# A change to a kernel

A Trainium2 kernel in raw Bass. Each change is traced through the code before it is run; then its result is given, and at the end why.

## The inputs

From the reference program:

~~~python
kernel_name = 'mk_xattn_seq_d4_seqx_r4_14c2b4'
~~~

The reference program's inputs, by name, type and shape:

~~~text
x: float32 [8, 256, 512]
ctx_2048: float32 [8, 256, 512]
mask_BxS2_ik0: int32 [8, 256]
L0_xattn_ln1_w: float32 [512]
L0_xattn_ln1_b: float32 [512]
L0_xattn_ln2_w: float32 [512]
L0_xattn_ln2_b: float32 [512]
L0_xattn_maa_x: float32 [512]
L0_xattn_maa_w1: float32 [512, 160]
L0_xattn_maa_w2: float32 [5, 32, 512]
L0_xattn_maa_stack: float32 [1, 5, 512]
L0_xattn_time_decay: float32 [512]
L0_xattn_td_w1: float32 [512, 64]
L0_xattn_td_w2: float32 [64, 512]
L0_xattn_u: float32 [32, 16, 1]
L0_xattn_Wr: float32 [512, 512]
L0_xattn_Wk: float32 [512, 512]
L0_xattn_Wv: float32 [512, 512]
L0_xattn_Wg: float32 [512, 512]
L0_xattn_Wo: float32 [512, 512]
L0_xattn_gn_w: float32 [512]
L0_xattn_gn_b: float32 [512]
L0_xattn_ffn_maa_k: float32 [512]
L0_xattn_ffn_maa_r: float32 [512]
L0_xattn_Wfk: float32 [512, 512]
L0_xattn_Wfr: float32 [512, 512]
L0_xattn_Wfv: float32 [512, 512]
L1_xattn_q_w: float32 [512, 512]
L1_xattn_q_b: float32 [512]
L1_xattn_kv_w: float32 [512, 1024]
L1_xattn_kv_b: float32 [1024]
L1_xattn_out_w: float32 [512, 512]
L1_xattn_out_b: float32 [512]
L1_xattn_postnorm_w: float32 [512]
L1_xattn_mlp_w1: float32 [512, 2048]
L1_xattn_mlp_b1: float32 [2048]
L1_xattn_mlp_w2: float32 [2048, 512]
L1_xattn_mlp_b2: float32 [512]
L2_xattn_ln1_w: float32 [512]
L2_xattn_ln1_b: float32 [512]
L2_xattn_ln2_w: float32 [512]
L2_xattn_ln2_b: float32 [512]
L2_xattn_maa_x: float32 [512]
L2_xattn_maa_w1: float32 [512, 160]
L2_xattn_maa_w2: float32 [5, 32, 512]
L2_xattn_maa_stack: float32 [5, 512]
L2_xattn_time_decay: float32 [512]
L2_xattn_decay_w1: float32 [512, 64]
L2_xattn_decay_w2: float32 [64, 512]
L2_xattn_faaaa: float32 [32, 16]
L2_xattn_Wr: float32 [512, 512]
L2_xattn_Wk: float32 [512, 512]
L2_xattn_Wv: float32 [512, 512]
L2_xattn_Wg: float32 [512, 512]
L2_xattn_Wo: float32 [512, 512]
L2_xattn_gn_w: float32 [512]
L2_xattn_gn_b: float32 [512]
L2_xattn_ffn_maa_k: float32 [512]
L2_xattn_ffn_maa_r: float32 [512]
L2_xattn_ffn_Wk: float32 [512, 512]
L2_xattn_ffn_Wr: float32 [512, 512]
L2_xattn_ffn_Wv: float32 [512, 512]
L3_xattn_w_q: float32 [512, 512]
L3_xattn_w_k: float32 [512, 512]
L3_xattn_w_v: float32 [512, 512]
L3_xattn_w_o: float32 [512, 512]
L3_xattn_alpha: float32 []
~~~

## The kernel

This version passes the check below. Parts that the changes do not touch are left out, as marked.

~~~python
import numpy as np
from contextlib import ExitStack
import concourse.bass as bass
from concourse import mybir
F32 = mybir.dt.float32
F32R = mybir.dt.float32r
I32 = mybir.dt.int32
ALU = mybir.AluOpType
ACT = mybir.ActivationFunctionType
AX = mybir.AxisListType.X
P = 128
E = 512
NC = E // P
B = 8
T = 256
TT = T // P
S = 16
HT = P // S
DM = 32
DD = 64
NG = 16
EPS = 1e-5
# ... lines 23 to 31 stand in the diff
    if not (isinstance(value, int) and value <= 0):
        eng.wait_ge(sem, value)
# ... lines 34 to 68 stand in the diff
    with ExitStack() as ctx:
        def sb(name, shape, dt=F32):
            return ctx.enter_context(nc.sbuf_tensor(tag + name, shape, dt))
        wr, wk, wv, wg, wo = (sb(n, [P, NC, E]) for n in ("wr", "wk", "wv", "wg", "wo"))
        wfk, wfr, wfv = (sb(n, [P, NC, E]) for n in ("wfk", "wfr", "wfv"))
        w1 = sb("w1", [P, NC, 5 * DM])
        w2 = sb("w2", [P, E])
        w2g = sb("w2g", [P, E])
        td1 = sb("td1", [P, NC, DD])
        td2 = sb("td2", [P, E])
        par = sb("par", [P, NPAR, NC])
        decay = [sb(f"decay{i}", [P, NC, T + 1]) for i in range(2)]
        kT = [sb(f"kT{i}", [P, NC, T]) for i in range(2)]
        rT = [sb(f"rT{i}", [P, NC, T]) for i in range(2)]
        vhi = [sb(f"vhi{i}", [P, NC, T], F32R) for i in range(2)]
# ... lines 84 to 103 stand in the diff
        hrs = small[:, 256:320]
        coef = small[:, 320:384]
        nhalf = k["nhalf"]
        def cm(x):
            return x[:, :].rearrange("p (c t) -> p c t", c=NC)
        def tm(x):
            return x[:, :].rearrange("p (s e) -> p s e", s=TT)
        D, V, O = k["D"], k["V"], k["O"]
        dcm = [d[:, :, :].rearrange("p b (c t) -> p (b c) t", t=T) for d in D]
        s = sems
        xs = x_src.rearrange("b (s p) e -> b p s e", p=P)
        xd = x_dst.rearrange("b (s p) e -> b p s e", p=P)
# ... lines 116 to 120 left out
        with nc.Block() as block:
            @block.sync
            def _(sp):
                for dst, name in ((w1, "w1"), (td1, "td1"), (wk, "Wk"), (wv, "Wv"), (wr, "Wr"), (wg, "Wg"),
                                  (wo, "Wo"), (wfr, "Wfr"), (wfk, "Wfk"), (wfv, "Wfv")):
                    sp.dma_start(dst[:, :, :], w[name].rearrange("(c p) n -> p c n", p=P)).then_inc(s["weights"], 16)
                sp.dma_start(w2[:, :], w["w2"][0:P, :]).then_inc(s["weights"], 16)
                sp.wait_ge(s["zeros"], up_to(layer, 7, 2))
                sp.dma_start(w2g[0:DM, :], w["w2"][P:P + DM, :]).then_inc(s["weights"], 16)
                sp.dma_start(td2[0:DD, :], w["td2"]).then_inc(s["weights"], 16)
                sp.dma_start(par[:, :, :], w["par"]).then_inc(s["weights"], 16)
# ... lines 132 to 145 stand in the diff
                pipeline(sp, layer, body)
            @block.tensor
            def _(pe):
                pe.wait_ge(s["weights"], up_to(layer, 16 * 14, 16 * 14))
                pe.wait_ge(s["zeros"], up_to(layer, 7, 7))
                def free(st, j):
                    wait(pe, s[f"free{j % 2}"], st.fills_before(j))
                    return job_of(st, j)
                def transposes_cm(dst, src):
                    for c in range(NC):
                        for tt in range(TT):
                            m = pe.transpose(dst[:, c, tt * P:(tt + 1) * P], src[:, tt, c * P:(c + 1) * P], ident[:, :])
                    return m
                def transposes_tm(dst, src):
                    for tt in range(TT):
                        for c in range(NC):
                            m = pe.transpose(dst[:, tt, c * P:(c + 1) * P], src[:, c, tt * P:(tt + 1) * P], ident[:, :])
                    return m
                def product_cm(dst, wt, x):
                    for o in range(NC):
                        for c in range(NC):
                            m = pe.matmul(dst[:, o, :], wt[:, c, o * P:(o + 1) * P], x[:, c, :],
                                          start=(c == 0), stop=(c == NC - 1))
                    return m
                def product_tm(dst, wt, x):
                    for tt in range(TT):
                        for c in range(NC):
                            m = pe.matmul(dst[:, tt, :], x[:, c, tt * P:(tt + 1) * P], wt[:, c, :],
                                          start=(c == 0), stop=(c == NC - 1))
                    return m
                def dense(st, j):
# ... lines 177 to 226 stand in the diff
                            m = pe.matmul(dc[:, o, :], td2[:, o * P:(o + 1) * P], td[:, :], start=True, stop=True)
                    elif j == A_CF:
                        pe.wait_ge(s["ruk"], up_to(st.na, 4, 4))
# ... lines 230 to 239 stand in the diff
                    for half in range(2):
                        n = 2 * g + half
                        if n >= 2:
                            pe.wait_ge(s["kv"], up_to(st.nb, 2 * NG, n - 1))
# ... lines 244 to 259 left out
                def body(st):
                    if st.wkv:
                        spread_v(st, 0)
                    for g in range(NG):
                        if st.wkv and g >= 1:
# ... lines 265 to 276 stand in the diff
            def _(act):
                act.wait_ge(s["weights"], up_to(layer, 16 * 14, 16 * 14))
                act.wait_ge(s["zeros"], up_to(layer, 7, 7))
                def dense(st, j):
                    dt_, dc = job_of(st, j)
                    q = st.parity
                    def made():
                        act.wait_ge(s["dense"], st.job(j))
# ... lines 285 to 322 stand in the diff
                        act.activation(kT[1 - q][:, :, :], dc, ACT.Copy).then_inc(fr, 1)
                    elif j == A_PR:
                        made()
                        act.activation(rT[1 - q][:, :, :], dc, ACT.Copy).then_inc(fr, 1)
                    elif j == A_PD1:
                        made()
                        act.activation(td[0:DD, :], dt_[0:DD, 0, 0:T], ACT.Tanh).then_inc(s["tanh_d"], 1)
                        act.wait_ge(s["tanh_d"], up_to(st.na, 1, 1))
                        act.nop().then_inc(fr, 1)
# ... lines 332 to 353 stand in the diff
                        if c >= 1:
# ... lines 355 to 368 stand in the diff
                            wkv(st, g)
# ... lines 370 to 383 stand in the diff
            @block.gpsimd
            def _(pool):
                pool.memset(w2g[:, :], 0.0).then_inc(s["zeros"], 1)
                pool.memset(td2[:, :], 0.0).then_inc(s["zeros"], 1)
# ... lines 388 to 392 left out
                def inverse_root(ssem, var, tmp, out, n, scale):
                    pool.tensor_scalar(tmp, var, scale, EPS, ALU.mult, ALU.add).then_inc(ssem, 1)
                    pool.wait_ge(ssem, up_to(n, 2, 1))
                    pool.tensor_tensor(out, tmp, nhalf[:, 0:tmp.shape[1]], ALU.pow).then_inc(ssem, 1)
                def dense(st, j):
                    q = st.parity
                    if j == C_OT:
# ... lines 400 to 422 stand in the diff
                        c = g // 4
                        pool.wait_ge(s["scanned"], up_to(st.nb, NG, g + 1))
                        pool.tensor_tensor(state[g % 2][:, :, :], state[g % 2][:, :, :],
                                           rT[st.parity][:, c:c + 1, :].broadcast_to([P, 4, T]),
                                           ALU.mult).then_inc(s["rs_pool"], 1)
                def body(st):
                    for g in range(NG):
# ... lines 430 to 436 stand in the diff
                    if st.ahead:
                        pool.wait_ge(s["v_low"], up_to(st.na, 1, 1))
# ... lines 439 to 450 stand in the diff
                        wait_apart(dve, s, s["stats" + which], up_to(n, 2, tt + 1))
                        dve.bn_aggr(mv[:, tt, :], stats[:, tt, :]).then_inc(s["moments" + which], 1)
# ... lines 453 to 540 stand in the diff
                        made()
# ... lines 542 to 557 stand in the diff
                    dve.wait_ge(s["s0_in"], up_to(st.nb, NG, g + 1))
                    dve.wait_ge(s["wrep"], up_to(st.nb, NC, c + 1))
                    if g >= 2:
# ... lines 561 to 567 stand in the diff
                        dve.tensor_tensor(state[g % 2][:, :, :], state[g % 2][:, :, :],
                                          rT[st.parity][:, c:c + 1, :].broadcast_to([P, 4, T]),
                                          ALU.mult).then_inc(s["rs"], 1)
                def body(st):
# ... lines 572 to 596 stand in the diff
    mine = [i for i in range(NG) if i not in ON_POOL]
    return up_to(st.nb, len(mine), mine.index(g) + 1)
NH = 16
DH = 32
KEYS = 2 * T
KT = KEYS // P
F = 2048
NF = F // P
# ... lines 605 to 609 left out
def latent_layer(nc, k, s, w, ctx_dram, mask, x_src, x_dst):
    ident, nhalf = k["ident"], k["nhalf"]
    with ExitStack() as ctx:
        def sb(name, shape, dt=F32):
            return ctx.enter_context(nc.sbuf_tensor("l_" + name, shape, dt))
        wq, wk, wv, wo = (sb(n, [P, NC, E]) for n in ("wq", "wk", "wv", "wo"))
        w1 = sb("w1", [P, NC, F])
        w2 = sb("w2", [P, NF, E])
        par = sb("par", [P, 4 * NC + NF])
# ... lines 619 to 631 left out
        small = sb("small", [P, 256])
# ... lines 633 to 638 left out
        rstd = small[:, 136:138]
        invT = sb("invT", [NH, T])
        D, V, O = k["D"], k["V"], k["O"]
# ... lines 642 to 650 left out
        xs = x_src.rearrange("b (s p) e -> b p s e", p=P)
        xd = x_dst.rearrange("b (s p) e -> b p s e", p=P)
        def made_value(n, j):
            return up_to(n, NJ_L, j + 1)
        def fills_before(n, j):
            return up_to(n, NJ_L // 2, j // 2)
# ... lines 657 to 659 left out
        with nc.Block() as block:
# ... lines 661 to 677 left out
            def _(pe):
                pe.wait_ge(s["l_weights"], 16 * 10)
                pe.wait_ge(s["l_zeros"], 2)
                def batch(n):
                    def free(j):
# ... lines 683 to 689 left out
                    def transposes_cm(dst, src):
                        for c in range(NC):
                            for tt in range(TT):
                                m = pe.transpose(dst[:, c, tt * P:(tt + 1) * P], src[:, tt, c * P:(c + 1) * P],
                                                 ident[:, :])
                        return m
                    def product_tm(dst, wt, x, n_in):
                        for tt in range(TT):
                            for c in range(n_in):
                                m = pe.matmul(dst[:, tt, :], x[:, c, tt * P:(tt + 1) * P], wt[:, c, :],
                                              start=(c == 0), stop=(c == n_in - 1))
                        return m
# ... lines 702 to 741 left out
                    def turn(h):
# ... lines 743 to 804 left out
            def _(act):
                act.wait_ge(s["l_weights"], 16 * 10)
                def batch(n):
                    def made(j):
                        act.wait_ge(s["l_dense"], made_value(n, j))
                        return D[j % 2], dcm[j % 2]
# ... lines 811 to 825 left out
                    def exps(h):
                        act.wait_ge(s["l_neg"], up_to(n, NH, h + 1))
                        for tt in range(TT):
                            p_ = probs[h % 2][tt]
                            act.activation(p_[:, :], p_[:, :], ACT.Exp, bias=neg[:, TT * h + tt:TT * h + tt + 1],
                                           scale=1.0 / DH, accum_out=total[:, tt * NH + h:tt * NH + h + 1])\
# ... lines 832 to 896 left out
                    def made(j):
                        dve.wait_ge(s["l_dense"], made_value(n, j))
                        return D[j % 2], dcm[j % 2]
# ... lines 900 to 957 left out
def cross_layer(nc, k, s, w, ctx_dram, x_src, out):
    ident = k["ident"]
    scale = float(E) ** -0.5
    with ExitStack() as ctx:
        def sb(name, shape, dt=F32):
            return ctx.enter_context(nc.sbuf_tensor("x_" + name, shape, dt))
        wq, wk, wv, wo = (sb(n, [P, NC, E]) for n in ("wq", "wk", "wv", "wo"))
# ... lines 965 to 976 left out
        small = sb("small", [P, 32])
        top, neg, total, inv, gain = (small[:, 4 * i:4 * i + TT] for i in range(5))
        D = k["D"]
        dcm = [d[:, :, :].rearrange("p b (c t) -> p (b c) t", t=T) for d in D]
        cs = ctx_dram.rearrange("b (s p) e -> b p s e", p=P)
        xs = x_src.rearrange("b (s p) e -> b p s e", p=P)
# ... lines 983 to 985 left out
        def fills_before(n, j):
            return up_to(n, 4 - j % 2, j // 2 + 2)
# ... lines 988 to 1079 left out
                    def made(j):
                        act.wait_ge(s["x_dense"], made_value(n, j))
                        return D[j % 2], dcm[j % 2]
# ... lines 1083 to 1106 left out
                    def made(j):
                        dve.wait_ge(s["x_dense"], made_value(n, j))
                        return D[j % 2], dcm[j % 2]
# ... lines 1110 to 1139 left out
def four_layers(nc, t, out):
    scratch = [nc.dram_tensor(f"x_after_{i}", [B, T, E], F32, kind="Internal").ap() for i in range(3)]
    with ExitStack() as ctx:
        def sb(name, shape, dt=F32):
            return ctx.enter_context(nc.sbuf_tensor(name, shape, dt))
# ... lines 1145 to 1177 left out
    row = np.arange(P) % S
# ... lines 1179 to 1194 left out
        td1, td2, u, fk, fr, fv = (a[pre + n] for n in names)
# ... lines 1196 to 1224 left out
~~~

## The check

Each version is built for the chip and then run in the instruction-level simulator with its race detector on. The run must end, and the outputs must be finite and agree with the reference within bounds. A version can fail by a data race, a semaphore race, a deadlock, NaN or inf, wrong values, a read of memory that it has not written, or a refusal by the build. The simulator fills memory that was never written with NaN and refuses most reads of bytes that still belong to an earlier tile. The race detector takes semaphore waits and drains, with what follows from them, as order. Queue order serves between TensorE's matmuls and transposes, except in the row-tile case below; on another engine it does not order a compute instruction's write after an earlier compute instruction's read, whatever the distance. It also counts as data races, when nothing orders them, two engines on one PSUM bank and 32-partition quadrant, reads included; two matmuls from different row tiles of one tiling mode into one bank and quadrant; and two Pool instructions in which different Q7 cores both read or both write the same 16 partitions, the cores being counted from each operand's start partition. A wait on an engine's compute instruction covers its earlier compute instructions. Most reads of SBUF or PSUM bytes last written under another tensor's name are refused, padding included.

## Change 1, to the kernel above

~~~diff
--- before.py
+++ after.py
@@ -23,9 +23,15 @@
 (LN1W, LN1B, MAAX, MAAK, MAAW, MAAV, MAAR, MAAG, DECAY, BONUS,
  GNW, GNB, LN2W, LN2B, FMK, FMR) = range(16)
 NPAR = 16
-(C_OT, C_GNT, C_WO, C_XT, C_FR, C_FK, C_FV,
- A_XT, A_W1, A_XK, A_XW, A_PK, A_XV, A_PD1, A_XR, A_PD2, A_PV, A_XG, A_PR, A_PG, A_CF, A_VT) = range(22)
-NJ_C, NJ_A = 7, 15
+(C_OT, A_XK, A_XW, A_PK, C_GNT, A_XR, C_WO, A_PD1, A_XG, A_PD2, C_XT, A_PR, C_FR, A_XV, C_FK, A_PG,
+ C_FV, A_CF, A_PV, A_VT, F_XT, F_W1) = range(22)
+NJ = 22
+IN_C = (C_OT, C_GNT, C_WO, C_XT, C_FR, C_FK, C_FV)
+IN_F = (F_XT, F_W1)
+MIXES = {A_XK: (0, 0, F_XT), A_XW: (1, 1, F_W1), A_XR: (3, 2, A_PK), A_XG: (4, 3, A_PD1), A_XV: (2, 4, A_PR)}
+SLOTS = [[C_OT, A_XK, A_XW], [A_PK], [C_GNT, A_XR], [C_WO], [A_PD1, A_XG, A_PD2], [C_XT, A_PR], [C_FR],
+         [A_XV], [C_FK], [A_PG], [C_FV], [A_CF], [A_PV], [A_VT], [F_XT], [F_W1]]
+ON_POOL = (1, 3, 5, 7, 9, 11, 13)
 def up_to(n, per, k):
     return n * per + k
 def wait(eng, sem, value):
@@ -34,35 +40,35 @@
 def wait_apart(eng, s, sem, value):
     eng.wait_ge(sem, value)
     eng.nop().then_inc(s["parted"], 1)
+def in_step(t, j):
+    return 0 <= (t - 1 if j in IN_C else t + 2 if j in IN_F else t + 1) < B
 class Step:
     def __init__(self, layer, t, u=None):
         tt = t if u is None else u * 2 + t
-        self.t = tt
-        self.parity = t % 2
-        self.wkv = 0 <= t < B
-        self.ahead = t + 1 < B
-        self.behind = 1 <= t
-        self.nb = tt + B * layer
-        self.na = tt + (1 + B * layer)
-        self.nc = tt + (B * layer - 1)
-        behind = (tt - 1) if t >= 1 else 0
-        self.steps = tt + (1 + (B + 2) * layer)
-        ahead = tt + 1 if t < B else B
-        self.jobs = ahead * NJ_A + behind * NJ_C + B * layer * (NJ_A + NJ_C)
-        self.fills = [ahead * 7 + behind * 4 + B * layer * 11, ahead * 8 + behind * 3 + B * layer * 11]
+        self.first_t, self.t, self.parity = t, tt, t % 2
+        self.wkv, self.behind = 0 <= t < B, in_step(t, C_OT)
+        self.ahead, self.first = in_step(t, A_XK), in_step(t, F_XT)
+        self.nb, self.nc = tt + B * layer, tt + (B * layer - 1)
+        self.na, self.nf = tt + (B * layer + 1), tt + (B * layer + 2)
+        self.steps = tt + (2 + (B + 3) * layer)
+        made = [sum(in_step(i, j) for i in range(-2, t) for j in range(p, NJ, 2)) + B * layer * NJ // 2
+                for p in range(2)]
+        self.fills = [m if u is None else u * NJ + m for m in made]
+        self.jobs = sum(made) if u is None else u * (2 * NJ) + sum(made)
     def job(self, j):
-        return self.jobs + (j + 1 if self.behind else j + 1 - NJ_C)
+        return self.jobs + sum(in_step(self.first_t, i) for i in range(j + 1))
     def fills_before(self, j):
-        first = 0 if self.behind else NJ_C
-        return self.fills[j % 2] + sum(1 for i in range(first, j) if i % 2 == j % 2)
+        return self.fills[j % 2] + sum(in_step(self.first_t, i) for i in range(j % 2, j, 2))
+    def read(self, j):
+        return self.fills_before(j) + 1
 def pipeline(eng, layer, body):
-    body(Step(layer, -1))
-    body(Step(layer, 0))
-    with eng.Fori(0, (B - 2) // 2) as u:
+    for t in (-2, -1, 0):
+        body(Step(layer, t))
+    with eng.Fori(0, 2) as u:
         body(Step(layer, 1, u))
         body(Step(layer, 2, u))
-    body(Step(layer, B - 1))
-    body(Step(layer, B))
+    for t in (5, 6, 7, 8):
+        body(Step(layer, t))
 def rwkv_layer(nc, layer, k, sems, w, x_src, x_dst):
     ident, stT, s0, selr, red, head8 = k["ident"], k["stT"], k["s0"], k["selr"], k["red"], k["head8"]
     tag = f"r{layer}_"
@@ -84,20 +90,21 @@
         vlo = [sb(f"vlo{i}", [P, NC, T], F32R) for i in range(2)]
         gT = [sb(f"gT{i}", [P, NC, T]) for i in range(2)]
         uv = [sb(f"uv{i}", [P, TT, E]) for i in range(2)]
-        oP = [sb(f"oP{i}", [P, NC, T]) for i in range(2)]
+        oP = sb("oP", [P, NC, T])
         wrep = sb("wrep", [P, 4, T])
-        drive = [sb(f"drive{i}", [P, 4, T]) for i in range(2)]
+        drive = sb("drive", [P, 4, T])
         state = [sb(f"state{i}", [P, 4, T]) for i in range(2)]
-        t0, t1, t2, t3, t4 = (sb(f"t{i}", [P, 1024]) for i in range(5))
+        a0, sx, m0, m1 = (sb(n, [P, 1024]) for n in ("a0", "sx", "m0", "m1"))
         ext = sb("ext", [P, NC, T + 1])
+        c0, c1, xr = (sb(n, [P, 1024]) for n in ("c0", "c1", "xr"))
+        ext2 = sb("ext2", [P, NC, T + 1])
         th = sb("th", [P, 4, T])
         thg = sb("thg", [P, T])
         td = sb("td", [P, T])
-        small = sb("small", [P, 512])
-        stats = small[:, 0:12].rearrange("p (a b) -> p a b", a=2)
-        mv = small[:, 16:20].rearrange("p (a b) -> p a b", a=2)
-        vare = small[:, 24:26]
-        rstd = small[:, 28:30]
+        small = sb("small", [P, 384])
+        norms = {w: (small[:, o:o + 12].rearrange("p (a b) -> p a b", a=2),
+                     small[:, o + 16:o + 20].rearrange("p (a b) -> p a b", a=2),
+                     small[:, o + 24:o + 26], small[:, o + 28:o + 30]) for w, o in (("1", 0), ("2", 32))}
         hsum = small[:, 64:128]
         hvar = small[:, 128:192]
         hve = small[:, 192:256]
@@ -132,14 +139,14 @@
                 sp.wait_ge(s["weights"], up_to(layer, 16 * 14, 16 * 14))
                 def body(st):
                     if st.behind:
-                        sp.dma_start(tm(t1), xs[st.t - 1]).then_inc(s["x_residual"], 16)
+                        sp.dma_start(tm(xr), xs[st.t - 1]).then_inc(s["x_residual"], 16)
                         wait_apart(sp, s, s["x_new"], up_to(st.nc, 1, 1))
-                        sp.dma_start(xd[st.t - 1], tm(t1)).then_inc(s["x_stored"], 16)
-                    if st.ahead:
-                        if st.behind:
-                            wait_apart(sp, s, s["dense"], st.job(C_FV))
-                        sp.dma_start(tm(t0), xs[st.t + 1]).then_inc(s["x_loaded"], 16)
-                        sp.wait_ge(s["x_loaded"], up_to(st.na, 16, 16))
+                        sp.dma_start(xd[st.t - 1], tm(xr)).then_inc(s["x_stored"], 16)
+                    if st.first:
+                        if st.ahead:
+                            wait_apart(sp, s, s["dense"], st.job(A_CF))
+                        sp.dma_start(tm(a0), xs[st.t + 2]).then_inc(s["x_loaded"], 16)
+                        sp.wait_ge(s["x_loaded"], up_to(st.nf, 16, 16))
                     if st.behind:
                         sp.wait_ge(s["x_stored"], up_to(st.nc, 16, 16))
                     step_end(sp, st)
@@ -177,50 +184,50 @@
                     dt_, dc = free(st, j)
                     q = st.parity
                     if j == C_OT:
-                        m = transposes_tm(dt_, oP[1 - q])
+                        m = transposes_tm(dt_, oP)
                     elif j == C_GNT:
                         pe.wait_ge(s["gn_scaled"], up_to(st.nc, 1, 1))
-                        m = transposes_cm(dc, tm(t3))
+                        m = transposes_cm(dc, tm(c1))
                     elif j == C_WO:
                         pe.wait_ge(s["gated"], up_to(st.nc, 1, 1))
-                        m = product_tm(dt_, wo, cm(t4))
+                        m = product_tm(dt_, wo, cm(c0))
                     elif j == C_XT:
                         pe.wait_ge(s["normed2"], up_to(st.nc, 2, 2))
-                        m = transposes_cm(dc, tm(t3))
+                        m = transposes_cm(dc, tm(c1))
                     elif j == C_FR:
                         pe.wait_ge(s["mix2"], up_to(st.nc, 8, 4))
-                        m = product_tm(dt_, wfr, cm(t0))
+                        m = product_tm(dt_, wfr, cm(c1))
                     elif j == C_FK:
                         pe.wait_ge(s["mix2"], up_to(st.nc, 8, 8))
-                        m = product_cm(dc, wfk, cm(t4))
+                        m = product_cm(dc, wfk, cm(c1))
                     elif j == C_FV:
                         pe.wait_ge(s["kk"], up_to(st.nc, 1, 1))
-                        m = product_tm(dt_, wfv, cm(t0))
-                    elif j == A_XT:
-                        pe.wait_ge(s["normed1"], up_to(st.na, 2, 2))
-                        m = transposes_cm(dc, tm(t3))
-                    elif j == A_W1:
-                        pe.wait_ge(s["mix0"], up_to(st.na, 4, 4))
-                        for c in range(NC):
-                            pe.matmul(dt_[:, 0, 0:T], w1[:, c, 0:P], cm(t4)[:, c, :], start=(c == 0), stop=(c == NC - 1))
-                        for c in range(NC):
-                            m = pe.matmul(dt_[0:DM, 0, T:2 * T], w1[:, c, P:P + DM], cm(t4)[:, c, :],
+                        m = product_tm(dt_, wfv, cm(c1))
+                    elif j == F_XT:
+                        pe.wait_ge(s["normed1"], up_to(st.nf, 2, 2))
+                        m = transposes_cm(dc, tm(m0))
+                    elif j == F_W1:
+                        pe.wait_ge(s["mix0"], up_to(st.nf, 4, 4))
+                        for c in range(NC):
+                            pe.matmul(dt_[:, 0, 0:T], w1[:, c, 0:P], cm(m1)[:, c, :], start=(c == 0), stop=(c == NC - 1))
+                        for c in range(NC):
+                            m = pe.matmul(dt_[0:DM, 0, T:2 * T], w1[:, c, P:P + DM], cm(m1)[:, c, :],
                                           start=(c == 0), stop=(c == NC - 1))
-                    elif j in (A_XK, A_XW, A_XV, A_XR, A_XG):
-                        f = (A_XK, A_XW, A_XV, A_XR, A_XG).index(j)
+                    elif j in MIXES:
+                        f = MIXES[j][0]
                         pe.wait_ge(s["tanh1"], up_to(st.na, 5, 5))
                         for o in range(NC):
                             lhs = w2 if f < 4 else w2g
                             m = pe.matmul(dc[:, o, :], lhs[:, o * P:(o + 1) * P], th[:, f, :] if f < 4 else thg[:, :],
                                           start=True, stop=True)
                     elif j in (A_PK, A_PV, A_PR, A_PG):
-                        f = {A_PK: 0, A_PV: 2, A_PR: 3, A_PG: 4}[j]
-                        pe.wait_ge(s["mixed"], up_to(st.na, 5, f + 1))
-                        m = product_cm(dc, (wk, None, wv, wr, wg)[f], cm((t3, t4)[f % 2]))
+                        turn, wt = {A_PK: (0, wk), A_PR: (2, wr), A_PG: (3, wg), A_PV: (4, wv)}[j]
+                        pe.wait_ge(s["mixed"], up_to(st.na, 5, turn + 1))
+                        m = product_cm(dc, wt, cm((m0, m1)[turn % 2]))
                     elif j == A_PD1:
                         pe.wait_ge(s["mixed"], up_to(st.na, 5, 2))
                         for c in range(NC):
-                            m = pe.matmul(dt_[0:DD, 0, 0:T], td1[:, c, :], cm(t4)[:, c, :], start=(c == 0), stop=(c == NC - 1))
+                            m = pe.matmul(dt_[0:DD, 0, 0:T], td1[:, c, :], cm(m1)[:, c, :], start=(c == 0), stop=(c == NC - 1))
                     elif j == A_PD2:
                         pe.wait_ge(s["tanh_d"], up_to(st.na, 1, 1))
                         for o in range(NC):
@@ -230,10 +237,10 @@
                         for tt in range(TT):
                             for c in range(NC):
                                 m = pe.matmul(dt_[:, 0, (tt * NC + c) * HT:(tt * NC + c + 1) * HT],
-                                              cm(t2)[:, c, tt * P:(tt + 1) * P], head8[:, :], start=True, stop=True)
+                                              cm(a0)[:, c, tt * P:(tt + 1) * P], head8[:, :], start=True, stop=True)
                     elif j == A_VT:
                         pe.wait_ge(s["v"], up_to(st.na, 1, 1))
-                        m = transposes_tm(dt_, cm(t1))
+                        m = transposes_tm(dt_, cm(m1))
                     m.then_inc(s["dense"], 1)
                 def spread_v(st, g):
                     c, jg = g // 4, g % 4
@@ -265,12 +272,12 @@
                             spread_v(st, g)
                             reduce_heads(st, g - 1)
                         for j in SLOTS[g]:
-                            if st.behind if j < NJ_C else st.ahead:
+                            if in_step(st.first_t, j):
                                 dense(st, j)
                     if st.wkv:
                         reduce_heads(st, NG - 1)
                         pe.wait_ge(s["reduced"], up_to(st.nb, NG, NG))
-                    pe.wait_ge(s["dense"], st.job(A_VT if st.ahead else C_FV))
+                    pe.wait_ge(s["dense"], st.job(NJ - 1))
                     step_end(pe, st)
                 pipeline(pe, layer, body)
             @block.scalar
@@ -285,38 +292,40 @@
                     fr = s[f"free{j % 2}"]
                     if j == C_OT:
                         act.wait_ge(s["centred"], up_to(st.nc, 1, 1))
-                        act.activation(t2[:, :], t3[:, :], ACT.Square).then_inc(s["squared"], 1)
+                        act.activation(oP[:, :, :].rearrange("p c t -> p (c t)"), c1[:, :], ACT.Square)\
+                           .then_inc(s["squared"], 1)
                     elif j == C_GNT:
                         made()
                         for c in range(NC):
-                            m = act.activation(cm(t4)[:, c, :], dc[:, c, :], ACT.Identity,
+                            m = act.activation(cm(c0)[:, c, :], dc[:, c, :], ACT.Identity,
                                                bias=par[:, GNB, c:c + 1], scale=par[:, GNW, c:c + 1])
                         m.then_inc(fr, 1)
-                    elif j in (C_XT, A_XT):
-                        lw, lb, row, n = (LN2W, LN2B, 0, st.nc) if j == C_XT else (LN1W, LN1B, 1, st.na)
-                        batch = st.t - 1 if j == C_XT else st.t + 1
-                        made()
-                        act.activation(ext[:, :, 0:1], stT[:, bass.ds(batch, 1), row, :].rearrange("p a c -> p c a"),
+                    elif j in (C_XT, F_XT):
+                        dst, lw, lb, row, batch = ((ext2, LN2W, LN2B, 0, st.t - 1) if j == C_XT
+                                                   else (ext, LN1W, LN1B, 1, st.t + 2))
+                        made()
+                        act.activation(dst[:, :, 0:1], stT[:, bass.ds(batch, 1), row, :].rearrange("p a c -> p c a"),
                                        ACT.Copy)
                         for c in range(NC):
-                            m = act.activation(ext[:, c, 1:T + 1], dc[:, c, :], ACT.Identity,
+                            m = act.activation(dst[:, c, 1:T + 1], dc[:, c, :], ACT.Identity,
                                                bias=par[:, lb, c:c + 1], scale=par[:, lw, c:c + 1])
                         m.then_inc(fr, 1)
                     elif j == C_FR:
                         made()
-                        act.activation(tm(t3), dt_[:, :, :], ACT.Tanh, scale=0.5).then_inc(fr, 1)
+                        act.wait_ge(s["mix2"], up_to(st.nc, 8, 8))
+                        act.activation(tm(c0), dt_[:, :, :], ACT.Tanh, scale=0.5).then_inc(fr, 1)
                     elif j == C_FK:
                         made()
-                        act.activation(cm(t2), dc, ACT.Relu).then_inc(fr, 1)
-                        act.wait_ge(fr, st.fills_before(j) + 1)
-                        act.activation(t0[:, :], t2[:, :], ACT.Square).then_inc(s["kk"], 1)
-                    elif j == A_W1:
+                        act.activation(cm(c1), dc, ACT.Relu).then_inc(fr, 1)
+                        act.wait_ge(fr, st.read(j))
+                        act.activation(c1[:, :], c1[:, :], ACT.Square).then_inc(s["kk"], 1)
+                    elif j == F_W1:
                         made()
                         for f in range(4):
                             act.activation(th[f * DM:(f + 1) * DM, f, :], dt_[f * DM:(f + 1) * DM, 0, 0:T],
                                            ACT.Tanh).then_inc(s["tanh1"], 1)
                         act.activation(thg[0:DM, :], dt_[0:DM, 0, T:2 * T], ACT.Tanh).then_inc(s["tanh1"], 1)
-                        act.wait_ge(s["tanh1"], up_to(st.na, 5, 5))
+                        act.wait_ge(s["tanh1"], up_to(st.nf, 5, 5))
                         act.nop().then_inc(fr, 1)
                     elif j == A_PK:
                         made()
@@ -332,22 +341,20 @@
                     elif j == A_PD2:
                         made()
                         for c in range(NC):
-                            m = act.activation(cm(t0)[:, c, :], dc[:, c, :], ACT.Exp, bias=par[:, DECAY, c:c + 1])
+                            m = act.activation(cm(a0)[:, c, :], dc[:, c, :], ACT.Exp, bias=par[:, DECAY, c:c + 1])
                         m.then_inc(fr, 1)
-                        act.wait_ge(fr, st.fills_before(j) + 1)
-                        act.activation(decay[1 - q][:, :, 1:T + 1], cm(t0), ACT.Exp, scale=-1.0).then_inc(s["decay"], 1)
+                        act.wait_ge(fr, st.read(j))
+                        act.activation(decay[1 - q][:, :, 1:T + 1], cm(a0), ACT.Exp, scale=-1.0).then_inc(s["decay"], 1)
                     elif j == A_PV:
                         made()
-                        if st.behind:
-                            act.wait_ge(s["x_stored"], up_to(st.nc, 16, 16))
-                        act.activation(t1[:, :], D[j % 2][:, :, :].rearrange("p b n -> p (b n)"), ACT.Copy).then_inc(s["v"], 1)
+                        act.activation(cm(m1), dc, ACT.Copy).then_inc(s["v"], 1)
                         act.wait_ge(s["v"], up_to(st.na, 1, 1))
                         act.nop().then_inc(fr, 1)
-                        act.activation(vhi[1 - q][:, :, :], cm(t1), ACT.Copy).then_inc(s["v_high"], 1)
+                        act.activation(vhi[1 - q][:, :, :], cm(m1), ACT.Copy).then_inc(s["v_high"], 1)
                     elif j == A_PG:
                         made()
                         act.wait_ge(s["decay"], up_to(st.na, 1, 1))
-                        act.activation(cm(t0), dc, ACT.Tanh, scale=0.5).then_inc(s["g_tanh"], 1)
+                        act.activation(cm(a0), dc, ACT.Tanh, scale=0.5).then_inc(s["g_tanh"], 1)
                 def wkv(st, g):
                     c, jg = g // 4, g % 4
                     if jg == 0:
@@ -355,14 +362,16 @@
                             act.wait_ge(s["scanned"], up_to(st.nb, NG, 4 * c))
                         act.activation(wrep[:, :, :], decay[st.parity][:, c:c + 1, 0:T].broadcast_to([P, 4, T]),
                                        ACT.Copy).then_inc(s["wrep"], 1)
-                    if g >= 2:
-                        act.wait_ge(s["scanned"], up_to(st.nb, NG, g - 1))
-                    act.activation(drive[g % 2][:, :, 0:1],
+                    if g >= 1:
+                        act.wait_ge(s["scanned"], up_to(st.nb, NG, g))
+                    act.activation(drive[:, :, 0:1],
                                    s0[:, bass.ds(st.t, 1), c, jg:S:4].rearrange("p a j -> p j a"),
                                    ACT.Copy).then_inc(s["s0_in"], 1)
                 def read_o(st, c):
                     act.wait_ge(s["reduced"], up_to(st.nb, NG, 4 * c + 4))
-                    act.activation(oP[st.parity][:, c, :], O[c % 2][:, 0:T], ACT.Copy).then_inc(s["o_read"], 1)
+                    if st.behind and c == 0:
+                        act.wait_ge(s["hvar"], up_to(st.nc, 1, 1))
+                    act.activation(oP[:, c, :], O[c % 2][:, 0:T], ACT.Copy).then_inc(s["o_read"], 1)
                 def body(st):
                     for g in range(NG):
                         if st.wkv:
@@ -370,14 +379,16 @@
                             if g % 4 == 1 and g >= 4:
                                 read_o(st, g // 4 - 1)
                         for j in SLOTS[g]:
-                            if st.behind if j < NJ_C else st.ahead:
+                            if in_step(st.first_t, j):
                                 dense(st, j)
                     if st.wkv:
                         read_o(st, NC - 1)
                         act.wait_ge(s["o_read"], up_to(st.nb, NC, NC))
-                    elif st.ahead:
-                        act.wait_ge(s["g_tanh"], up_to(st.na, 1, 1))
-                    else:
+                    if st.first:
+                        act.wait_ge(s["tanh1"], up_to(st.nf, 5, 5))
+                    if st.ahead:
+                        act.wait_ge(s["v_high"], up_to(st.na, 1, 1))
+                    if st.behind:
                         act.wait_ge(s["kk"], up_to(st.nc, 1, 1))
                     step_end(act, st)
                 pipeline(act, layer, body)
@@ -400,23 +411,25 @@
                         wait_apart(pool, s, s["hvar"], up_to(st.nc, 1, 1))
                         inverse_root(s["hrs"], hvar, hve, hrs, st.nc, 1.0 / S)
                         pool.wait_ge(s["hrs"], up_to(st.nc, 2, 2))
-                        v = t3[:, :].rearrange("p (h j) -> p h j", j=S)
+                        v = c1[:, :].rearrange("p (h j) -> p h j", j=S)
                         pool.tensor_tensor(v, v, hrs.unsqueeze(2).broadcast_to([P, TT * NC * HT, S]),
                                            ALU.mult).then_inc(s["gn_scaled"], 1)
                     elif j == C_WO:
+                        _, mv, vare, rstd = norms["2"]
                         wait_apart(pool, s, s["moments2"], up_to(st.nc, 2, 2))
                         inverse_root(s["rstd2"], mv[:, :, 1], vare, rstd, st.nc, 1.0)
-                    elif j == A_XT:
-                        wait_apart(pool, s, s["moments1"], up_to(st.na, 2, 2))
-                        inverse_root(s["rstd1"], mv[:, :, 1], vare, rstd, st.na, 1.0)
-                    elif j in (A_XK, A_XW, A_XV, A_XR, A_XG):
-                        f = (A_XK, A_XW, A_XV, A_XR, A_XG).index(j)
-                        pool.wait_ge(s["shift_mixed"], up_to(st.na, 20, 4 * f + 4))
-                        m = cm((t3, t4)[f % 2])
+                    elif j == F_XT:
+                        _, mv, vare, rstd = norms["1"]
+                        wait_apart(pool, s, s["moments1"], up_to(st.nf, 2, 2))
+                        inverse_root(s["rstd1"], mv[:, :, 1], vare, rstd, st.nf, 1.0)
+                    elif j in MIXES:
+                        turn = MIXES[j][1]
+                        pool.wait_ge(s["shift_mixed"], up_to(st.na, 20, 4 * turn + 4))
+                        m = cm((m0, m1)[turn % 2])
                         pool.tensor_tensor(m, m, ext[:, :, 1:T + 1], ALU.add).then_inc(s["mixed"], 1)
                     elif j == A_PV:
                         pool.wait_ge(s["v_high"], up_to(st.na, 1, 1))
-                        pool.tensor_tensor(vlo[1 - q][:, :, :], cm(t1), vhi[1 - q][:, :, :].bitcast(F32),
+                        pool.tensor_tensor(vlo[1 - q][:, :, :], cm(m1), vhi[1 - q][:, :, :].bitcast(F32),
                                            ALU.subtract).then_inc(s["v_low"], 1)
                 def wkv(st, g):
                     if g in ON_POOL:
@@ -430,7 +443,7 @@
                         if st.wkv:
                             wkv(st, g)
                         for j in SLOTS[g]:
-                            if st.behind if j < NJ_C else st.ahead:
+                            if in_step(st.first_t, j):
                                 dense(st, j)
                     if st.wkv:
                         pool.wait_ge(s["rs_pool"], up_to(st.nb, len(ON_POOL), len(ON_POOL)))
@@ -439,12 +452,15 @@
                         pool.wait_ge(s["mixed"], up_to(st.na, 5, 5))
                     if st.behind:
                         pool.wait_ge(s["rstd2"], up_to(st.nc, 2, 2))
+                    if st.first:
+                        pool.wait_ge(s["rstd1"], up_to(st.nf, 2, 2))
                     step_end(pool, st)
                 pipeline(pool, layer, body)
             @block.vector
             def _(dve):
                 dve.wait_ge(s["weights"], up_to(layer, 16 * 14, 16 * 14))
-                def layernorm(x, n, which):
+                def layernorm(x, out, n, which):
+                    stats, mv, _, rstd = norms[which]
                     for tt in range(TT):
                         dve.bn_stats(stats[:, tt, :], x[:, tt, :]).then_inc(s["stats" + which], 1)
                     for tt in range(TT):
@@ -453,88 +469,93 @@
                     dve.wait_ge(s["moments" + which], up_to(n, 2, 2))
                     dve.wait_ge(s["rstd" + which], up_to(n, 2, 2))
                     for tt in range(TT):
-                        dve.tensor_scalar(tm(t3)[:, tt, :], x[:, tt, :], mv[:, tt, 0:1], rstd[:, tt:tt + 1],
+                        dve.tensor_scalar(out[:, tt, :], x[:, tt, :], mv[:, tt, 0:1], rstd[:, tt:tt + 1],
                                           ALU.subtract, ALU.mult).then_inc(s["normed" + which], 1)
-                def shift(st, j):
-                    dve.wait_ge(s[f"free{j % 2}"], st.fills_before(j) + 1)
-                    dve.tensor_tensor(cm(t2), ext[:, :, 0:T], ext[:, :, 1:T + 1], ALU.subtract)\
-                       .then_inc(s["shifted2" if j == C_XT else "shifted1"], 1)
-                def mix(out, coef_row, sem):
+                def shift(src, out, sem):
+                    dve.tensor_tensor(cm(out), src[:, :, 0:T], src[:, :, 1:T + 1], ALU.subtract).then_inc(sem, 1)
+                def mix(out, shifted, src, coef_row, sem):
                     for c in range(NC):
-                        dve.scalar_tensor_tensor(out=cm(out)[:, c, :], in0=cm(t2)[:, c, :],
-                                                 scalar=par[:, coef_row, c:c + 1], in1=ext[:, c, 1:T + 1],
+                        dve.scalar_tensor_tensor(out=cm(out)[:, c, :], in0=cm(shifted)[:, c, :],
+                                                 scalar=par[:, coef_row, c:c + 1], in1=src[:, c, 1:T + 1],
                                                  op0=ALU.mult, op1=ALU.add).then_inc(sem, 1)
                 def dense(st, j):
                     dt_, dc = job_of(st, j)
                     q = st.parity
                     def made():
                         dve.wait_ge(s["dense"], st.job(j))
+                    def read(j):
+                        dve.wait_ge(s[f"free{j % 2}"], st.read(j))
                     fr = s[f"free{j % 2}"]
                     if j == C_OT:
                         made()
                         for tt in range(TT):
                             m = dve.tensor_tensor(
-                                tm(t0)[:, tt, :].rearrange("p (c h j) -> p c h j", c=NC, h=HT),
+                                tm(c0)[:, tt, :].rearrange("p (c h j) -> p c h j", c=NC, h=HT),
                                 dt_[:, tt, :].rearrange("p (c j h) -> p c h j", c=NC, h=HT),
                                 uv[1 - q][:, tt, :].rearrange("p (c h j) -> p c h j", c=NC, h=HT), ALU.add)
                         m.then_inc(fr, 1)
-                        dve.wait_ge(fr, st.fills_before(j) + 1)
-                        o = t0[:, :].rearrange("p (h j) -> p h j", j=S)
+                        read(j)
+                        o = c0[:, :].rearrange("p (h j) -> p h j", j=S)
                         dve.tensor_reduce(hsum, o, AX, ALU.add).then_inc(s["hsum"], 1)
                         dve.wait_ge(s["hsum"], up_to(st.nc, 1, 1))
-                        dve.scalar_tensor_tensor(out=t3[:, :].rearrange("p (h j) -> p h j", j=S),
+                        dve.scalar_tensor_tensor(out=c1[:, :].rearrange("p (h j) -> p h j", j=S),
                                                  in0=hsum.unsqueeze(2).broadcast_to([P, TT * NC * HT, S]),
                                                  scalar=-1.0 / S, in1=o, op0=ALU.mult, op1=ALU.add)\
                            .then_inc(s["centred"], 1)
-                        dve.wait_ge(s["squared"], up_to(st.nc, 1, 1))
-                        dve.tensor_reduce(hvar, t2[:, :].rearrange("p (h j) -> p h j", j=S), AX, ALU.add)\
-                           .then_inc(s["hvar"], 1)
                     elif j == C_GNT:
-                        dve.wait_ge(fr, st.fills_before(j) + 1)
-                        dve.scalar_tensor_tensor(out=cm(t4), in0=cm(t4), scalar=0.5, in1=gT[1 - q][:, :, :],
+                        read(j)
+                        dve.scalar_tensor_tensor(out=cm(c0), in0=cm(c0), scalar=0.5, in1=gT[1 - q][:, :, :],
                                                  op0=ALU.mult, op1=ALU.mult).then_inc(s["gated"], 1)
                     elif j == C_WO:
                         made()
                         dve.wait_ge(s["x_residual"], up_to(st.nc, 16, 16))
-                        dve.tensor_tensor(tm(t1), tm(t1), dt_[:, :, :], ALU.add).then_inc(fr, 1)
-                        dve.wait_ge(fr, st.fills_before(j) + 1)
-                        layernorm(tm(t1), st.nc, "2")
+                        dve.tensor_tensor(tm(xr), tm(xr), dt_[:, :, :], ALU.add).then_inc(fr, 1)
+                        read(j)
+                        layernorm(tm(xr), tm(c1), st.nc, "2")
                     elif j == C_XT:
-                        shift(st, j)
+                        read(j)
+                        shift(ext2, c0, s["shifted2"])
                         dve.wait_ge(s["shifted2"], up_to(st.nc, 1, 1))
-                        mix(t0, FMR, s["mix2"])
-                        mix(t4, FMK, s["mix2"])
+                        mix(c1, c0, ext2, FMR, s["mix2"])
+                    elif j == C_FR:
+                        made()
+                        mix(c1, c0, ext2, FMK, s["mix2"])
                     elif j == C_FV:
                         made()
-                        dve.wait_ge(s["free0"], st.fills_before(C_FR) + 1)
-                        dve.scalar_tensor_tensor(out=tm(t3), in0=tm(t3), scalar=1.0, in1=dt_[:, :, :],
+                        read(C_FR)
+                        dve.scalar_tensor_tensor(out=tm(c0), in0=tm(c0), scalar=1.0, in1=dt_[:, :, :],
                                                  op0=ALU.add, op1=ALU.mult).then_inc(fr, 1)
-                        dve.wait_ge(fr, st.fills_before(j) + 1)
-                        dve.scalar_tensor_tensor(out=t1[:, :], in0=t3[:, :], scalar=0.5, in1=t1[:, :],
+                        read(j)
+                        dve.scalar_tensor_tensor(out=xr[:, :], in0=c0[:, :], scalar=0.5, in1=xr[:, :],
                                                  op0=ALU.mult, op1=ALU.add).then_inc(s["x_new"], 1)
-                    elif j == A_XT:
-                        shift(st, j)
-                        dve.wait_ge(s["shifted1"], up_to(st.na, 1, 1))
-                        mix(t4, MAAX, s["mix0"])
-                    elif j in (A_XK, A_XW, A_XV, A_XR, A_XG):
-                        f = (A_XK, A_XW, A_XV, A_XR, A_XG).index(j)
-                        made()
-                        dve.wait_ge(s["dense"], st.job((A_W1, A_W1, A_PK, A_PD1, A_PV)[f]))
-                        for c in range(NC):
-                            m = dve.scalar_tensor_tensor(out=cm((t3, t4)[f % 2])[:, c, :], in0=dc[:, c, :],
-                                                         scalar=par[:, MAAK + f, c:c + 1], in1=cm(t2)[:, c, :],
+                    elif j == F_XT:
+                        read(j)
+                        shift(ext, sx, s["shifted1"])
+                        dve.wait_ge(s["shifted1"], up_to(st.nf, 1, 1))
+                        if st.ahead:
+                            dve.wait_ge(s["dense"], st.job(A_VT))
+                            dve.wait_ge(s["v_low"], up_to(st.na, 1, 1))
+                        mix(m1, sx, ext, MAAX, s["mix0"])
+                    elif j in MIXES:
+                        f, turn, last = MIXES[j]
+                        made()
+                        if turn >= 2:
+                            dve.wait_ge(s["dense"], st.job(last))
+                        for c in range(NC):
+                            m = dve.scalar_tensor_tensor(out=cm((m0, m1)[turn % 2])[:, c, :], in0=dc[:, c, :],
+                                                         scalar=par[:, MAAK + f, c:c + 1], in1=cm(sx)[:, c, :],
                                                          op0=ALU.add, op1=ALU.mult).then_inc(s["shift_mixed"], 1)
-                        dve.wait_ge(s["shift_mixed"], up_to(st.na, 20, 4 * f + 4))
+                        dve.wait_ge(s["shift_mixed"], up_to(st.na, 20, 4 * turn + 4))
                         dve.nop().then_inc(fr, 1)
                     elif j == A_PG:
                         dve.wait_ge(s["g_tanh"], up_to(st.na, 1, 1))
-                        dve.scalar_tensor_tensor(out=gT[1 - q][:, :, :], in0=cm(t0), scalar=1.0, in1=dc,
+                        dve.scalar_tensor_tensor(out=gT[1 - q][:, :, :], in0=cm(a0), scalar=1.0, in1=dc,
                                                  op0=ALU.add, op1=ALU.mult).then_inc(fr, 1)
-                    elif j == A_PR:
-                        dve.wait_ge(fr, st.fills_before(j) + 1)
-                        dve.wait_ge(s[f"free{A_PK % 2}"], st.fills_before(A_PK) + 1)
-                        for c in range(NC):
-                            dve.scalar_tensor_tensor(out=cm(t2)[:, c, :], in0=rT[1 - q][:, c, :],
+                        read(j)
+                        read(A_PR)
+                        read(A_PK)
+                        for c in range(NC):
+                            dve.scalar_tensor_tensor(out=cm(a0)[:, c, :], in0=rT[1 - q][:, c, :],
                                                      scalar=par[:, BONUS, c:c + 1], in1=kT[1 - q][:, c, :],
                                                      op0=ALU.mult, op1=ALU.mult).then_inc(s["ruk"], 1)
                     elif j == A_CF:
@@ -542,16 +563,18 @@
                         dve.tensor_copy(coef, dt_[:, 0, 0:TT * NC * HT]).then_inc(fr, 1)
                     elif j == A_VT:
                         made()
-                        dve.wait_ge(s[f"free{A_CF % 2}"], st.fills_before(A_CF) + 1)
+                        read(A_CF)
                         dve.tensor_tensor(uv[1 - q][:, :, :].rearrange("p s (h j) -> p (s h) j", j=S),
                                           dt_[:, :, :].rearrange("p s (h j) -> p (s h) j", j=S),
                                           coef.unsqueeze(2).broadcast_to([P, TT * NC * HT, S]), ALU.mult).then_inc(fr, 1)
                 def wkv(st, g):
                     c = g // 4
                     k_ = kT[st.parity][:, c:c + 1, 0:T - 1].broadcast_to([P, 2, T - 1])
+                    if g >= 1:
+                        dve.wait_ge(s["scanned"], up_to(st.nb, NG, g))
                     for half in range(2):
                         dve.wait_ge(s["spread"], up_to(st.nb, 2 * NG, 2 * g + half + 1))
-                        dve.tensor_tensor(drive[g % 2][:, 2 * half:2 * half + 2, 1:T],
+                        dve.tensor_tensor(drive[:, 2 * half:2 * half + 2, 1:T],
                                           V[half][:, :].rearrange("p (i t) -> p i t", i=2)[:, :, 0:T - 1], k_,
                                           ALU.mult).then_inc(s["kv"], 1)
                     dve.wait_ge(s["kv"], up_to(st.nb, 2 * NG, 2 * g + 2))
@@ -561,7 +584,7 @@
                         dve.wait_ge(s["reduced"], up_to(st.nb, NG, g - 1))
                     dve.tensor_tensor_scan(state[g % 2][:, :, :].rearrange("p j t -> p (j t)"),
                                            wrep[:, :, :].rearrange("p j t -> p (j t)"),
-                                           drive[g % 2][:, :, :].rearrange("p j t -> p (j t)"),
+                                           drive[:, :, :].rearrange("p j t -> p (j t)"),
                                            0.0, ALU.mult, ALU.add).then_inc(s["scanned"], 1)
                     if g not in ON_POOL:
                         dve.wait_ge(s["scanned"], up_to(st.nb, NG, g + 1))
@@ -572,25 +595,28 @@
                     for g in range(NG):
                         if st.wkv:
                             wkv(st, g)
-                        if st.ahead and A_XT in SLOTS[g]:
-                            dve.wait_ge(s["x_loaded"], up_to(st.na, 16, 16))
-                            if st.behind:
-                                dve.wait_ge(s["x_new"], up_to(st.nc, 1, 1))
-                            layernorm(tm(t0), st.na, "1")
+                        if st.behind and g == 1:
+                            dve.wait_ge(s["squared"], up_to(st.nc, 1, 1))
+                            dve.tensor_reduce(hvar, oP[:, :, :].rearrange("p c (h j) -> p (c h) j", j=S), AX, ALU.add)\
+                               .then_inc(s["hvar"], 1)
+                        if st.first and F_XT in SLOTS[g]:
+                            dve.wait_ge(s["x_loaded"], up_to(st.nf, 16, 16))
+                            if st.ahead:
+                                dve.wait_ge(s["dense"], st.job(A_PV))
+                            layernorm(tm(a0), tm(m0), st.nf, "1")
                         for j in SLOTS[g]:
-                            if st.behind if j < NJ_C else st.ahead:
+                            if in_step(st.first_t, j):
                                 dense(st, j)
                     if st.wkv:
                         dve.wait_ge(s["rs"], rs_value(st, NG - 1))
                     if st.ahead:
-                        dve.wait_ge(s[f"free{A_VT % 2}"], st.fills_before(A_VT) + 1)
+                        dve.wait_ge(s[f"free{A_VT % 2}"], st.read(A_VT))
+                    if st.first:
+                        dve.wait_ge(s["mix0"], up_to(st.nf, 4, 4))
                     if st.behind:
                         dve.wait_ge(s["x_new"], up_to(st.nc, 1, 1))
                     step_end(dve, st)
                 pipeline(dve, layer, body)
-SLOTS = [[C_OT], [], [C_GNT], [C_WO], [], [C_XT], [C_FR, C_FK], [C_FV], [A_XT, A_W1],
-         [A_XK, A_XW], [A_PK, A_XV], [A_PD1, A_XR], [A_PD2, A_PV], [A_XG, A_PR], [A_PG, A_CF], [A_VT]]
-ON_POOL = (1, 3, 5, 7, 9, 11, 13)
 def rs_value(st, g):
     if g in ON_POOL:
         return up_to(st.nb, len(ON_POOL), ON_POOL.index(g) + 1)
~~~

### Trace

1. Hunks in diff order.
   - Constants: 22 jobs renumbered; `MIXES`, `SLOTS`, `ON_POOL`, `IN_C`, `IN_F`.
   - `Step`: new counts, `first_t`, `nf`, `read`; `pipeline` runs t=-2..8, with the loop covering 1..4.
   - Buffers: one `oP`, one `drive`; `t0..t4` become `a0 sx m0 m1 c0 c1 xr ext2`; `small` is 384 wide with two `norms` sets.
   - SP: `xr` residual and store, `a0` load for batch t+2.
   - PE: operands renamed, jobs regrouped, final wait `st.job(NJ - 1)`.
   - ACT: square goes into `oP`, new `mix2` wait, `drive` and `oP` waits.
   - Pool: rstd split by norm, mixes by turn.
   - DVE: hvar moved to g==1, second mix moved to C_FR, ruk moved to A_PG, `drive` wait, layernorm placement.

2. Does job numbering match issue order? Flattened `SLOTS` is C_OT 0, XK 1, XW 2, PK 3, GNT 4, XR 5, WO 6, PD1 7, XG 8, PD2 9, XT 10, PR 11, FR 12, XV 13, FK 14, PG 15, FV 16, CF 17, PV 18, VT 19, F_XT 20, F_W1 21. That is the enumeration. Even jobs: seven C, three A (2, 8, 18), one F = 11; odd jobs: ten A, one F = 11. So `B * layer * NJ // 2` = 88 per parity and layer is exact.

3. Step counts. t=-2: F only, nf=0, jobs=0, end wait 2. t=-1: A and F, 15 jobs. t=0: A, F and wkv. At t=1 everything is active, nc=0. In the loop each trip adds 2 steps, 22 fills per parity (`u * NJ`) and 44 jobs (`u * (2 * NJ)`). u=1, t=2 is step 4, whose F batch is 6, in range. t=5 has F batch 7; t=6 has no F; t=7 no A; t=8 only C batch 7. Eleven steps agree with `(B + 3) * layer`, starting at 0. Parity is preserved because the trip advances by 2.

4. Do the free semaphores get one increment per job? DVE: OT, XK, XW, XR, WO, XG, XV, PG, FV, CF, VT. ACT: PK, GNT, PD1, PD2, XT, PR, FR, FK, PV, F_XT, F_W1. That is 22. PE waits `fills_before(j)` before refilling the same D, so increments from ACT and DVE are chained through the next fill and `made()`. `read(j)` is one above it. No rival increment can satisfy it early.

5. `m0`/`m1`. XK->m0, XW->m1, XR->m0 after PK, XG->m1 after PD1, XV->m0 after PR. PE waits mixed 1, 2, 3, 4, 5 for PK, PD1, PR, PG, PV, matching those turns. ACT overwrites m1 at PV after `made()`, when PG (15) has finished. Layernorm overwrites m0 only after `dense` reaches A_PV. F_XT's mix writes m1 after A_VT and `v_low`; the latter follows `v_high`, closing the ACT and Pool reads too. At t=-2 neither exists.

6. `a0`. SP loads it for t+2 after dense A_CF, the last reader; ruk writes precede CF by its `ruk` wait. PD2's exponent, the decay read, tanh of PG (after `decay`) and ruk (after `read(A_PG)`) are serial. DVE's layernorm waits `x_loaded`. For t=-2 SP loads immediately.

7. `sx`, `ext`, `th`. ACT rewrites ext after dense F_XT; PE passed PV, hence mixed 5 and shift_mixed 20, so the Pool adds are over. Shift writes sx behind `read(F_XT)`, following the same chain. F_W1 rewrites th only after PE has passed A_XV. These reuses are ordered.

8. `c0`/`c1`/`xr`. Centred c1 is squared, then Pool scales after hvar, then GNT transposes. ACT writes c0 in GNT after this chain, so DVE's reads of c0 are finished. Layernorm writes c1 after dense C_WO. XT's shift and first mix come after `read(C_XT)`. Is the second mix into c1 racing PE? C_FR's `made()` puts it after the wfr product. Tanh into c0 waits mix2 8, so both mixes have read c0. FK's relu into c1 follows its product, square waits the free, and PE FV waits `kk`. SP stores xr after `x_new`, and `x_stored` precedes the step end.

9. Single `oP`. Step t's C_OT reads the previous output. Square overwrites it after `centred`, itself after dense C_OT. The reduction runs at DVE g==1, and `read_o` c==0 (ACT g=5) waits hvar. The flattened square has 4 x 256 = 1024 elements, and `(c h) j` gives 64 groups of 16, equal to c1's old grouping.

10. Single `drive`. ACT's column 0 and DVE's kv columns for group g both wait `scanned` g; the scan waits kv and s0_in. At g=0 the step end and final rs wait close the reuse.

11. Does the new interleaving deadlock? In step 1, Pool slot 0 C_OT waits hvar. DVE gives it after wkv(1), which needs spread(1), s0_in 2 and scanned 1. PE's slot 0 (OT, XK, XW) needs no Pool result, then it issues spread(1); ACT's square needs only centred. Pool then does XK, XW and wkv(1), so PE's PK and reduce(1) proceed. DVE wkv(1) waits for no Pool product. At g=3 Pool's wkv(3) waits scan(3), ahead of DVE's WO in DVE order. At g=6 ACT waits mix2 8, DVE waits dense C_FR, PE needs mix2 4 from g=5: acyclic. At g=12 Pool waits v_high from the same slot; at g=14 DVE's layernorm waits Pool rstd1, Pool waits moments1. No cycle. At t=8 without wkv, hvar is still issued, being outside `if st.wkv`.

12. PSUM: PG's ACT and DVE readers of D[1] are separated by `g_tanh`. Matmul destinations keep their slices of `D[j % 2]` and start flags. The Trainium skill's bank-by-quadrant collision rule is met by `made()` and `free`.

13. Space per partition, layer buffers: weights and par 75520; decay 8224; kT, rT, vhi, vlo, gT, uv 49152; oP, wrep, drive, state 20480; a0, sx, m0, m1, c0, c1, xr, ext, ext2 36896; th, thg, td 6144; small 1536. Total 197952 bytes, about 3.5 KiB above before. The Trainium skill gives about 208 KiB usable, leaving about 14,900 for shared constants. Their sizes stand in omitted lines, so the total cannot be formed. In `small`, norms end at 64 and coef at 384.

14. Names and first reads: th, thg and td keep their names and their place among the 7 zeros. ext2 gets column 0 and 1..T from ACT before shift. c0, c1, xr, sx, m0 and m1 are written before any read. `step_end` and `job_of` are omitted and taken as unchanged.

15. Weighing: every traced reuse closes. The riskiest new access is ACT's square into the shared `oP` and its rewrite by `read_o`, closed by `act.wait_ge(s["hvar"], up_to(st.nc, 1, 1))`. The remaining doubt is the SBUF total. The forecast is a pass.

Verdict before the run: it passes the check (chance of passing: 82 in 100).

### Result

The version passed the check.

## Why change 1 passed

A near version failed with a data race:

~~~text
RaceCondition: Single-core race (core 0)
WRITE(r0_a0) without proper synchronization with prior op READ(r0_a0) which is DVE instruction #34, but this WRITE is only synchronized with DVE instructions through #33.
Prior Instruction I-5056 : DVE TensorScalarPtr wait:S[s_g_tanh]>=1 out=[dt.float32@r0_gT0_set:[[1024, 128], [1, 1024]]] in=[dt.float32@r0_a0_set:[[1024, 128], [1, 1024]], 1, dt.float32@D1_set:[[1024, 128], [1, 1024]]] op0=AluOpType.add reverse0=False op1=AluOpType.mult reverse1=False apply_transpose=False is_tensor_scalar_addr=False is_scalar_tensor_tensor=True is_tensor_tensor_scan=False negate_second_output=False  update:S[s_free1]++1
[cut]
~~~

From that version to this one:

~~~diff
--- before.py
+++ after.py
@@ -552,4 +552,5 @@
                         dve.scalar_tensor_tensor(out=gT[1 - q][:, :, :], in0=cm(a0), scalar=1.0, in1=dc,
                                                  op0=ALU.add, op1=ALU.mult).then_inc(fr, 1)
+                        read(j)
                         read(A_PR)
                         read(A_PK)
@@ -570,4 +571,6 @@
                     c = g // 4
                     k_ = kT[st.parity][:, c:c + 1, 0:T - 1].broadcast_to([P, 2, T - 1])
+                    if g >= 1:
+                        dve.wait_ge(s["scanned"], up_to(st.nb, NG, g))
                     for half in range(2):
                         dve.wait_ge(s["spread"], up_to(st.nb, 2 * NG, 2 * g + half + 1))
~~~

The easiest place to break is `a0` inside the A_PG branch. DVE reads `cm(a0)`, where ACT left the gate's tanh, to form `gT[1 - q]`. The same branch then rewrites `cm(a0)` with the bonus product that feeds A_CF. Both instructions run on DVE, and the check's stated rule is that queue order there does not order a write after an earlier read.

The added `read(j)` closes this. With j = A_PG it waits for the `free1` increment carried by the gate instruction itself. In the first A step (t = -1) that value is 9: one fill from F_W1, seven odd jobs before A_PG, and its own. The other waits, `read(A_PR)` and `read(A_PK)`, ask `free1` only for 7 and 3, so they cannot cover it.

The near version lacks `read(j)`. It also lacks the `scanned` wait in `wkv`, which does not run at t = -1 and so has no part in this message. The message names I-5056, which waits on `s_g_tanh`, reads `r0_a0` and `D1`, writes `r0_gT0` and increments `s_free1`. That is the gate instruction, DVE #34, while the write is covered only through #33. The writer is cut off; it is likely the first bonus write into `a0`.

On a chip. No chip run of this version is shown, and a pass in the simulator leaves that open.

The trace in hindsight. The forecast was right. Step 6 decided it: "ruk (after `read(A_PG)`)" names the order that the message shows missing, though step 15 ranked the `oP` rewrite as riskier. Step 13 is wrong on one harmless count: the `norms` slices end at column 62 of `small`, not 64. Steps 13 and 14 rested on left-out lines: the shared constants' sizes, the "7 zeros", `step_end` and `job_of`. The pass settles that the build found space (step 13's sum is 197952 bytes, about 14,900 below the limit of about 208 KiB) and that the step ends sufficed in the simulator.

To carry over. When a moved instruction on VectorE overwrites a buffer that the instruction before it reads, check that a wait covers that reader, by its own increment or a later compute instruction's, or that an explicit drain stands between; a wait on the same semaphore at an earlier job's lower value does not order the pair under this check.
